# A change to a kernel

A Trainium2 kernel in raw Bass. Each change is traced through the code before it is run; then its result is given, and at the end why.

## The inputs

From the reference program:

~~~python
kernel_name = 'mk_rec_standalone_d1_rec_r8_67ad18'
~~~

The reference program's inputs, by name, type and shape:

~~~text
r_coords: float32 [2048, 10, 2]
r_region_idx: int32 [2048, 10]
r_poi_idx: int32 [2048, 10]
r_car_idx: int32 [2048]
r_week_idx: int32 [2048]
r_time_idx: int32 [2048]
L0_rec_region_tbl: float32 [1250, 8]
L0_rec_poi_tbl: float32 [64, 4]
L0_rec_car_tbl: float32 [62500, 16]
L0_rec_week_tbl: float32 [7, 3]
L0_rec_time_tbl: float32 [1440, 8]
L0_rec_W_rp: float32 [12, 32]
L0_rec_b_rp: float32 [32]
L0_rec_W_co: float32 [2, 8]
L0_rec_b_co: float32 [8]
L0_rec_conv_w: float32 [3, 40, 32]
L0_rec_conv_b: float32 [32]
L0_rec_Wih0: float32 [1024, 59]
L0_rec_Whh0: float32 [1024, 256]
L0_rec_bih0: float32 [1024]
L0_rec_bhh0: float32 [1024]
L0_rec_Wih1: float32 [1024, 256]
L0_rec_Whh1: float32 [1024, 256]
L0_rec_bih1: float32 [1024]
L0_rec_bhh1: float32 [1024]
L0_rec_W1: float32 [256, 512]
L0_rec_b1: float32 [512]
L0_rec_W2: float32 [512, 1024]
L0_rec_b2: float32 [1024]
L0_rec_W3: float32 [1024, 512]
L0_rec_b3: float32 [512]
~~~

## The kernel

This version passes the check below. Parts that the changes do not touch are left out, as marked.

~~~python
from contextlib import ExitStack
import concourse.bass as bass
from concourse import mybir
F32 = mybir.dt.float32
F32R = mybir.dt.float32r
F16 = mybir.dt.float16
BF16 = mybir.dt.bfloat16
I32 = mybir.dt.int32
ALU = mybir.AluOpType
ACT = mybir.ActivationFunctionType
AX = mybir.AxisListType
P = 128
NCOL = 512
GATE_I, GATE_F, GATE_G, GATE_O = range(4)
GATE_ORDER = (GATE_I, GATE_G, GATE_F, GATE_O)
HI, LO = 0, 1
DMA = 16
EXP_ONE = 1 << 23
EXP_MASK = 0x7F800000
EXP_LEAST = 121 * EXP_ONE
SCALE_FROM = (127 + 14 + 127) * EXP_ONE
UNSCALE_BY = 14 * EXP_ONE
PAIR = 2
PAIR_WIN = 4
HOT_STEPS = 6
class Cell:
    def __init__(self, layer, t, counts, bank0, before, slots=None, first=False, last=False, batch=None,
                 x_part=None):
        self.layer, self.t, self.first, self.last = layer, t, first, last
        self.batch, self.x_part = batch, x_part
        self.left = None
        self.leaves = False
        self.opening = False
        self.opens_f = layer == 0 and isinstance(t, int) and t == 1
        self.tile, self.half, self.rec, self.split = counts
        self.bank0 = bank0
        self.before = before
        self.read_slot, self.write_slot = slots if slots else ((t + 1) % 2, t % 2)
        self.gates = [g for g in GATE_ORDER if not (first and g == GATE_F)]
    def place(self, j, g):
        return j * len(self.gates) + self.gates.index(g)
    def bank(self, j, g):
        return (self.bank0 + self.place(j, g)) % 4
class Base:
    def __init__(self, n, steps, reg):
        self.batch = n
        tiles, halves = 8 * steps - 2, 2 * steps
        self.tiles, self.halves, self.recs = reg(n * tiles), reg(n * halves), reg(n * (halves - 2))
    def tile(self, t):
        return self.tiles + (8 * t - 2 if t else 0)
    def counts(self, layer, t):
        rec = self.recs + (2 * t - 2 if t else 0)
        return self.tile(t), self.halves + 2 * t, rec, (self.halves if layer == 0 else self.recs) + 2 * t
def plain(v):
    return v
def make_cell(base, layer, t, bank0, before, last_t):
    x_part = {(0, 0): 0, (0, 1): 1, (0, 2): 1}.get((layer, t))
    return Cell(layer, t, base.counts(layer, t), bank0, before, first=(t == 0), last=(layer == 1 and t == last_t),
                batch=base.batch, x_part=x_part)
def opening_cells(steps):
    base = Base(0, steps, plain)
    first = make_cell(base, 0, 0, 0, None, steps - 1)
    first.opening = True
    second = make_cell(base, 0, 1, 6 % 4, (0, base.tile(1)), steps - 1)
    second.x_part = None
    return first, second
def stages(eng, nbatch, steps):
    snap = eng.snap
    last_t = steps - 1
    tiles = 8 * steps - 2
    def cell(base, layer, t, bank0, before):
        return "cell", make_cell(base, layer, t, bank0, before, last_t)
    def body(n, following):
        reg = plain if isinstance(n, int) else snap
        base = Base(n, steps, reg)
        bank = 14 % 4
        yield cell(base, 1, 0, bank, (0, base.tile(2)))
        bank = (bank + 6) % 4
        yield cell(base, 0, 2, bank, (1, base.tile(1)))
        yield cell(base, 1, 1, bank, (0, base.tile(3)))
        yield cell(base, 0, 3, bank, (1, base.tile(2)))
        yield "turn", n, 1
        yield "conv", n, 1
        yield cell(base, 1, 2, bank, (0, base.tile(4)))
        with eng.Fori(0, steps - 6) as u:
            t = snap(u + 4)
            even, odd = snap(t % 2), snap((u + 1) % 2)
            tile, half = snap(base.tiles + u * 8 + 22), snap(base.halves + u * 2 + 6)
            rec = snap(base.recs + u * 2 + 4)
            yield "cell", Cell(0, t, (tile + 8, half + 2, rec + 2, half + 2), bank, (1, tile), slots=(odd, even),
                               batch=n, x_part=2)
            yield "cell", Cell(1, None, (tile, half, rec, rec + 2), bank, (0, tile + 16), slots=(even, odd))
        yield cell(base, 0, last_t - 1, bank, (1, base.tile(last_t - 2)))
        if following:
            yield "turn", n + 1, 0
            yield "turn_emb", n + 1
        yield cell(base, 1, last_t - 2, bank, (0, base.tile(last_t)))
        yield cell(base, 0, last_t, bank, (1, base.tile(last_t - 1)))
        if following:
            yield "conv", n + 1, 0
            yield "emb_gates", n + 1, 0
        upper = cell(base, 1, last_t - 1, bank, (0, base.tiles + tiles))
        upper[1].leaves = following
        yield upper
        before = (0, base.tiles + tiles)
        if following:
            yield "emb_gates", n + 1, 1
            after = Base(n + 1, steps, reg)
            opening = cell(after, 0, 0, bank, (1, base.tile(last_t)))
            opening[1].left = upper[1]
            yield opening
            bank = (bank + 6) % 4
            before = (0, after.tile(1))
            yield "emb_gates", n + 1, 2
            yield cell(base, 1, last_t, bank, before)
            yield cell(after, 0, 1, bank, (1, base.tiles + tiles))
        else:
            yield cell(base, 1, last_t, bank, (1, base.tile(last_t)))
        yield "head", n
    assert tiles * 2 % 4 == 0 and steps > 6
    with eng.Fori(0, nbatch - 1) as n:
        yield from body(n, True)
    yield from body(nbatch - 1, False)
def build(nc, d):
    B, T, _ = d["r_coords"].shape
    REG, D_REG = d["region_tbl"].shape
    POI, D_POI = d["poi_tbl"].shape
    CAR, D_CAR = d["car_tbl"].shape
    WEEK, D_WEEK = d["week_tbl"].shape
    TIME, D_TIME = d["time_tbl"].shape
    D_RP = d["W_rp"].shape[1]
    D_CO = d["W_co"].shape[1]
    TAPS, D_NV, D_CONV = d["conv_w"].shape
    D_FEAT = D_REG + D_POI + 2
    D_EMB = D_CAR + D_WEEK + D_TIME
    D_X = D_CONV + D_EMB
    GATES, H = d["Whh0"].shape
    HK = H // P
    M = GATES // P
    D1, D2, D3 = d["W1"].shape[1], d["W2"].shape[1], d["W3"].shape[1]
    K1, K2, O = D1 // P, D2 // P, D3 // P
    STEPS = T - TAPS + 1
    NB = B // NCOL
    GR = NCOL // P
    TT = P // D_CONV
    CH = STEPS // TT
    WIN = (TT + TAPS - 1)
    KF = WIN * D_FEAT
    KP = PAIR_WIN * D_FEAT
    Q = 32
    HALF = NCOL // 2
    assert HK == 2 and M == 8 and CH == 2 and D_RP + D_CO == D_NV and D_CONV == Q and D_EMB <= Q
    assert POI & (POI - 1) == 0 and TT == 2 * PAIR and PAIR_WIN == PAIR + TAPS - 1 and HOT_STEPS == WIN
    assert K1 == 4 and K2 == 8 and O == 4
    with ExitStack() as ctx:
        def sb(name, shape, dt, stack=ctx):
            return stack.enter_context(nc.sbuf_tensor(name, shape, dt))
        def sem(name):
            return ctx.enter_context(nc.semaphore(name))
# ... lines 160 to 165 left out
        feat = sb("feat", [P, GR, T, D_FEAT], F32)
        emb = sb("emb", [P, GR, 4, Q], F32)
        feat_t = sb("feat_t", [KF, CH, NCOL], F32)
        relu_part = sb("relu_part", [P, NCOL], F32)
# ... lines 170 to 195 left out
        with ExitStack() as early:
            poi_all = sb("poi_all", [POI, NCOL, T], I32, early)
            poi_hot = sb("poi_hot", [POI, NCOL, HOT_STEPS], BF16, early)
            PAD = (WIN - 1) * D_FEAT
# ... lines 200 to 207 left out
            poi_number = sb("poi_number", [POI, 1], F32, early)
        x_in = sb("x_in", [3 * Q, STEPS, NCOL], F32R)
        emb_gates = sb("emb_gates", [P, M, NCOL], F32)
        gates, cell_c, tanh_c, h_part = [], [], [], []
        def layer_buffers(layer):
            gates.append(sb(f"gates{layer}", [P, HK, 4, NCOL], F32))
            cell_c.append(sb(f"cell_c{layer}", [P, HK, NCOL], F32))
            tanh_c.append(sb(f"tanh_c{layer}", [P, HK, NCOL], F32))
            h_part.append(sb(f"h_part{layer}", [P, 2, 2, HK, NCOL], F16))
# ... lines 217 to 235 left out
        acc = ctx.enter_context(nc.psum_tensor("acc", [P, 4, NCOL], F32))
        aux = ctx.enter_context(nc.psum_tensor("aux", [P, 4, NCOL], F32))
# ... lines 238 to 244 left out
        w1_in, w2_in, b2_in, w3_in, b3_in = (sem("w1_in"), [sem("w2_in0"), sem("w2_in1")], sem("b2_in"), sem("w3_in"),
                                             sem("b3_in"))
        rows_first_in, rows_in = sem("rows_first_in"), [sem("rows0_in"), sem("rows1_in")]
        emb_rows_in = sem("emb_rows_in")
        zeroed, proj_zeroed = sem("zeroed"), sem("proj_zeroed")
        ident_zero, ident_ready = sem("ident_zero"), sem("ident_ready")
# ... lines 251 to 258 left out
        wx_acc, wx_hi_put, wx_lo_put = sem("wx_acc"), sem("wx_hi_put"), sem("wx_lo_put")
        emb_copied = sem("emb_copied")
        band_acc, band_put = sem("band_acc"), sem("band_put")
        w1_turned, w1_put = sem("w1_turned"), sem("w1_put")
# ... lines 263 to 274 left out
        def both(name):
            return [sem(f"{name}{layer}") for layer in range(2)]
        gate_acc, gate_act = both("gate_acc"), both("gate_act")
        gate_sum = sem("gate_sum")
        ig_done, fc_done, c_done, tanh_c_done = both("ig_done"), both("fc_done"), both("c_done"), both("tanh_c_done")
# ... lines 280 to 283 left out
        OPENING_TILES = 6
        OWN_STEPS = (WIN, T - WIN)
        tables = {"region": d["region_tbl"], "poi": d["poi_tbl"], "car": d["car_tbl"],
                  "week": d["week_tbl"], "time": d["time_tbl"]}
        EMB_PARTS = [[(j, g, i) for i, g in enumerate((GATE_I, GATE_G, GATE_O))] for j in range(HK)]
        EMB_PARTS.append([(j, GATE_F, 2 * j) for j in range(HK)])
        EMB_BEFORE = (0, 3, 6)
        QUARTERS = [(k, q) for k in range(HK) for q in range(2)]
        WH_BANKS = ((0, 1, 2, 3), (2, 0, 1, 3), (0, 1, 2, 3))
        acc_read = (gate_sum, gate_act[1])
        PAIR_DMAS = 3 * PAIR * 2
        def x_count(part, n):
            return ((n * 3 + PAIR_DMAS) * DMA, (n * 3 * (TT - 1) + PAIR_DMAS) * DMA, (n + 1) * (3 * TT * DMA))[part]
        def is_first(n):
            return isinstance(n, int) and n == 0
        def rows_count(n, c):
            if c == 0:
                return (n * (2 * GR * WIN) + GR * (WIN - PAIR_WIN)) * DMA
            return (n + 1) * (2 * GR * (T - WIN) * DMA)
        def chunk_of(n, c):
            return n * CH + c + 1
        block = ctx.enter_context(nc.Block())
        def put_x(eng, t, rows, chunk_cols, cols, put):
            for q, part in enumerate((conv_hi, conv_lo, conv_hi)):
                eng.dma_start(x_in[q * Q:(q + 1) * Q, t, cols].bitcast(F32),
                              part[rows, :, :].rearrange("p c n -> p (c n)")[:, chunk_cols].bitcast(F32)
                              ).then_inc(put, DMA)
        def put_pair(eng, s):
            for k in range(PAIR):
                for half in range(2):
                    row = (half * PAIR + k) * D_CONV
                    put_x(eng, s * PAIR + k, slice(row, row + D_CONV), slice(s * HALF, (s + 1) * HALF),
                          slice(half * HALF, (half + 1) * HALF), x_put[s])
        @block.sync
        def _(sp):
            def load(out, src, loaded):
                sp.dma_start(out, src, allow_slow_non_contiguous=True).then_inc(loaded, DMA)
            def load_rows(k):
                load(idx_raw[k][:, :, :].rearrange("p (n g) t -> p n g t", g=GR),
                     d[f"r_{k}_idx"].rearrange("(n p g) t -> p n g t", p=P, g=GR), idx_in[k])
            load_rows("region")
            for k in ("car", "week", "time"):
                load(idx_raw[k][:, :, 0].rearrange("p (n g) -> p n g", g=GR),
                     d[f"r_{k}_idx"].rearrange("(n p g) -> p n g", p=P, g=GR), idx_in[k])
            load(w1_nat[:, :, :], d["W1"].rearrange("(a p) n -> p a n", p=P), w1_in)
            load(w1_t[:, :, H], d["b1"].rearrange("(k p) -> p k", p=P), w1_in)
            w2_rows = d["W2"].rearrange("(k p) n -> p k n", p=P)
            load(w2[:, :, 0:D2 // 2], w2_rows[:, :, 0:D2 // 2], w2_in[0])
            load(w_nat[0][:, :, :], d["Whh0"].rearrange("(m p) k -> p m k", p=P), w_in[0])
            load(w2[:, :, D2 // 2:D2], w2_rows[:, :, D2 // 2:D2], w2_in[1])
            load(w3[:, :, :], d["W3"].rearrange("(k p) n -> p k n", p=P), w3_in)
            for i, k in ((1, "Wih1"), (2, "Whh1")):
                load(w_nat[i][:, :, :], d[k].rearrange("(m p) k -> p m k", p=P), w_in[i])
            load_rows("poi")
            for s in range(2):
                sp.wait_ge(conv_hi_put, s + 1)
                sp.wait_ge(conv_lo_put, s + 1)
                put_pair(sp, s)
            out_rows = d["out"].rearrange("(n p g) o -> p n g o", p=P, g=GR)
            for stage in stages(sp, NB, STEPS):
                kind = stage[0]
                if kind == "conv":
                    n, c = stage[1:]
                    sp.wait_ge(conv_hi_put, chunk_of(n, c) + 1)
                    sp.wait_ge(conv_lo_put, chunk_of(n, c) + 1)
                    for k in range(TT):
                        t = c * TT + k
                        put_x(sp, t, slice(k * D_CONV, (k + 1) * D_CONV), slice(c * NCOL, (c + 1) * NCOL),
                              slice(0, NCOL), x_put[0 if t == 0 else c + 1])
                elif kind == "head":
                    n = stage[1]
                    for g in range(GR):
                        sp.wait_ge(y_put, n * GR + g + 1)
                        sp.dma_start(out_rows[:, n, g, :], y[:, g, :]).then_inc(y_out, DMA)
                    sp.wait_ge(y_out, (n + 1) * GR * DMA)
                    sp.sem_inc(y_free, 1)
            sp.wait_ge(y_out, NB * GR * DMA)
        @block.gpsimd
        def _(pool):
            nc.gpsimd.memset(proj_t[:, :], 0.0).then_inc(proj_zeroed, 1)
            nc.gpsimd.memset(ident[:, :], 0.0).then_inc(ident_zero, 1)
            pool.wait_ge(ident_zero, 1)
            nc.gpsimd.affine_select(out=ident[:, :], in_=ident[:, :], compare_op=ALU.not_equal, fill=1.0,
                                    base=0, pattern=[[-1, P]], channel_multiplier=1).then_inc(ident_ready, 1)
            nc.gpsimd.iota(poi_number[:, :], pattern=[[0, 1]], base=0, channel_multiplier=1,
                           allow_small_or_imprecise_dtypes=True).then_inc(number_ready, 1)
            nc.gpsimd.memset(wx_rep[:, :, 3:7, D_EMB:Q], 0.0).then_inc(wx_copied, 1)
            nc.gpsimd.memset(emb[:, :, 0, D_EMB:Q], 0.0).then_inc(zeroed, 1)
            pool.wait_ge(zeroed, 1)
            for n in range(NB):
                def gather(k, out, g, t, landed):
                    pool.indirect_dma_start(out, None, tables[k],
                                            bass.IndirectOffsetOnAxis(ap=idx[k][:, n * GR + g, t:t + 1], axis=0)
                                            ).then_inc(landed, DMA)
                def gather_steps(begin, end, poi, landed):
                    for t in range(begin, end):
                        for g in range(GR):
                            gather("region", feat[:, g, t, 0:D_REG], g, t, landed)
                            if poi:
                                gather("poi", feat[:, g, t, D_REG:D_REG + D_POI], g, t, landed)
                def copy_coords():
                    nc.gpsimd.tensor_copy(feat[:, :, :, D_REG + D_POI:D_FEAT],
                                          coords[:, n * GR:(n + 1) * GR, :].rearrange("p g (t c) -> p g t c", c=2)
                                          ).then_inc(coords_put, 1)
                def gather_emb():
                    for g in range(GR):
                        gather("car", emb[:, g, 0, 0:D_CAR], g, 0, emb_rows_in)
                        gather("week", emb[:, g, 0, D_CAR:D_CAR + D_WEEK], g, 0, emb_rows_in)
                        gather("time", emb[:, g, 0, D_CAR + D_WEEK:D_EMB], g, 0, emb_rows_in)
                if n == 0:
                    pool.wait_ge(idx_ready, 1)
                    gather_steps(0, PAIR_WIN, False, rows_first_in)
                    pool.wait_ge(coords_in, DMA)
                    copy_coords()
                    pool.wait_ge(idx_ready, 4)
                    gather_emb()
                    gather_steps(PAIR_WIN, WIN, False, rows_in[0])
                    pool.wait_ge(idx_ready, 5)
                    gather_steps(WIN, T, True, rows_in[1])
                else:
                    for c in range(CH):
                        pool.wait_ge(turned[c], n)
                    copy_coords()
                    gather_steps(0, WIN, True, rows_in[0])
                    pool.wait_ge(emb_turned, n)
                    gather_emb()
                    gather_steps(WIN, T, True, rows_in[1])
                    pool.wait_ge(emb_rows_in, (n + 1) * (3 * GR * DMA))
                    nc.gpsimd.tensor_copy(emb[:, :, 1:4, :],
                                          emb[:, :, 0, :].unsqueeze(2).to_broadcast([P, GR, 3, Q])
                                          ).then_inc(emb_copied, 1)
        @block.scalar
        def _(act):
            def load(out, src, loaded):
                act.dma_start(out, src, allow_slow_non_contiguous=True).then_inc(loaded, DMA)
            nc.scalar.preload_act_table(ACT.Sigmoid)
            act.wait_ge(proj_zeroed, 1)
            load(proj_t[0:D_RP, PAD:PAD + D_REG + D_POI], d["W_rp"].rearrange("i o -> o i"), proj_in)
            load(proj_t[D_RP:D_NV, PAD + D_REG + D_POI:PAD + D_FEAT], d["W_co"].rearrange("i o -> o i"), proj_in)
            load(conv_w[:, :, :], d["conv_w"].rearrange("k i o -> i k o"), proj_in)
            load(proj_bias[0:D_RP, 0], d["b_rp"], proj_in)
            load(proj_bias[D_RP:D_NV, 0], d["b_co"], proj_in)
            for k in range(TT):
                load(conv_b[k * D_CONV:(k + 1) * D_CONV, 0], d["conv_b"], proj_in)
            load(poi_all[:, :, :].rearrange("k b t -> k (b t)"),
                 d["r_poi_idx"][0:NCOL, :].rearrange("(a b) t -> a (b t)", a=1).partition_broadcast(POI)[:, 0, :],
                 poi_all_in)
            load(poi_tbl[:, :], d["poi_tbl"], poi_tbl_in)
            load(wx_nat[:, :, 0:D_X], d["Wih0"].rearrange("(m p) k -> p m k", p=P), wx_in)
            load(coords[:, :, :].rearrange("p (n g) x -> p n g x", g=GR),
                 d["r_coords"].rearrange("(n p g) t c -> p n g (t c)", p=P, g=GR), coords_in)
            load(b2_col[:, :], d["b2"].rearrange("(k p) -> p k", p=P), b2_in)
            def put_w12(m):
                bank = acc[:, (m + 2) % 4, :]
                act.wait_ge(w12_acc, m + 1)
                nc.scalar.copy(w12_t[:, m, 0:H], bank[:, 0:H]).then_inc(w12_put, 1)
                nc.scalar.activation(w12_t[:, m, H:H + 1], bank[:, H:H + 1], ACT.Identity,
                                     bias=b2_col[:, m:m + 1]).then_inc(w12_put, 1)
            def put_wh_hi(i):
                for a, (k, q) in enumerate(QUARTERS):
                    act.wait_ge(wh_acc, 4 * i + a + 1)
                    nc.scalar.copy(wh[:, i, HI, k, q * NCOL:(q + 1) * NCOL], aux[:, WH_BANKS[i][a], :]
                                   ).then_inc(wh_hi_put, 1)
            def put_wx_hi():
                for b in range(4):
                    act.wait_ge(wx_acc, b + 1)
                    out, rows = (wx, 3 * Q) if b < 2 else (we, 4 * Q)
                    nc.scalar.copy(out[0:rows, b % 2 * NCOL:(b % 2 + 1) * NCOL], aux[0:rows, b, :]
                                   ).then_inc(wx_hi_put, 1)
            def put_head_t(o):
                act.wait_ge(head_t_acc, o + 1)
                nc.scalar.copy(head_t[:, o, :], acc[:, o, 0:H + 1]).then_inc(head_t_put, 1)
            def put_turned(out, source, ready, count, put):
                act.wait_ge(ready, count)
                nc.scalar.copy(out, source).then_inc(put, 1)
            def elu_parts(chunk, cols):
                act.wait_ge(conv_acc, chunk + 1)
                if is_first(chunk):
                    act.wait_ge(band_put, 3)
                else:
                    act.wait_ge(conv_lo_put, chunk)
                nc.scalar.activation(neg_part[:, cols], aux[:, 3, cols], ACT.Relu,
# ... lines 466 to 471 left out
            def emb_tanhs(n, source):
                act.wait_ge(emb_turned, n + 1)
                if not is_first(n):
                    act.wait_ge(emb_ready, n * 2)
                nc.scalar.activation(emb_tanh[:, :], source, ACT.Tanh).then_inc(emb_act, 1)
            def put_emb_gates(n, part):
                for i, (j, g, bank) in enumerate(EMB_PARTS[part]):
                    act.wait_ge(emb_gates_acc, n * M + EMB_BEFORE[part] + i + 1)
                    nc.scalar.copy(emb_gates[:, g * HK + j, :], aux[:, bank, :]).then_inc(emb_gates_put, 1)
            def cell_acts(s):
                layer = s.layer
                for j in range(HK):
                    if layer == 1:
                        act.wait_ge(h_done[1], ahead + s.half + j - 1)
                    for g in s.gates:
                        count = s.tile + s.place(j, g) + 1
                        if layer == 0 and not s.opening:
                            act.wait_ge(gate_sum, count)
                            source = gates[0][:, j, g, :]
                        else:
                            act.wait_ge(gate_acc[layer], count)
                            source = acc[:, s.bank(j, g), :]
                        m = g * HK + j
                        nc.scalar.activation(gates[layer][:, j, g, :], source,
                                             ACT.Tanh if g == GATE_G else ACT.Sigmoid,
                                             bias=gate_bias[:, layer, m:m + 1],
                                             scale=unscale[:, layer, m:m + 1]).then_inc(gate_act[layer], 1)
                    act.wait_ge(c_done[layer], s.half + j + 1)
                    nc.scalar.activation(tanh_c[layer][:, j, :], cell_c[layer][:, j, :], ACT.Tanh
                                         ).then_inc(tanh_c_done[layer], 1)
            act.wait_ge(wx_in, DMA)
            for k, first_col, copies, width in ((0, 0, 3, D_CONV), (3, D_CONV, 4, D_EMB)):
                nc.scalar.copy(wx_rep[:, :, k:k + copies, 0:width],
                               wx_nat[:, :, first_col:first_col + width].unsqueeze(2)
                               .to_broadcast([P, M, copies, width])).then_inc(wx_copied, 1)
            for b in range(2):
                act.wait_ge(w1_turned, b + 1)
# ... lines 509 to 513 left out
            load(b3_row[:, :], d["b3"].rearrange("(a n) -> a n", a=1).partition_broadcast(P)[:, 0, :], b3_in)
            act.wait_ge(b2_in, DMA)
            for m in range(4):
                put_w12(m)
# ... lines 518 to 533 left out
            act.wait_ge(bias_ready, 1)
            first, second = opening_cells(STEPS)
            cell_acts(first)
            for part in range(3):
# ... lines 538 to 541 left out
            cell_acts(second)
            for stage in stages(act, NB, STEPS):
                kind = stage[0]
                if kind == "turn":
# ... lines 546 to 556 left out
        def _(dve):
# ... lines 558 to 560 left out
            def indices(i, k, rows):
                dve.wait_ge(idx_in[k], DMA)
                raw = idx_raw[k]
                wrap = idx_wrap[:, :, 0:raw.shape[2]]
# ... lines 565 to 573 left out
            def row_scales(layer, matrices, steps):
                for i in matrices:
                    dve.wait_ge(w_in[i], DMA)
                    nc.vector.tensor_reduce(row_max[:, i, :], w_nat[i][:, :, :], AX.X, ALU.max,
                                            apply_absolute_value=True).then_inc(prep, 1)
                steps += len(matrices)
                dve.wait_ge(prep, steps)
                if len(matrices) == 2:
                    nc.vector.tensor_tensor(row_max[:, 1, :], row_max[:, 1, :], row_max[:, 2, :], ALU.max
                                            ).then_inc(prep, 1)
                    steps += 1
                    dve.wait_ge(prep, steps)
                bits = exp_bits[:, layer, :]
                nc.vector.tensor_scalar(bits, row_max[:, layer, :].bitcast(I32), EXP_MASK, None,
                                        ALU.bitwise_and).then_inc(prep, 1)
                dve.wait_ge(prep, steps + 1)
                nc.vector.tensor_scalar(bits, bits, float(EXP_LEAST), None, ALU.max).then_inc(prep, 1)
                dve.wait_ge(prep, steps + 2)
                nc.vector.tensor_scalar(row_scale[:, layer, :].bitcast(I32), bits, -1.0, float(SCALE_FROM),
                                        ALU.mult, ALU.add).then_inc(prep, 1)
                nc.vector.tensor_scalar(unscale[:, layer, :].bitcast(I32), bits, float(-UNSCALE_BY), None,
                                        ALU.add).then_inc(prep, 1)
                dve.wait_ge(prep, steps + 4)
                if layer == 0:
                    dve.wait_ge(ident_ready, 1)
                nc.vector.tensor_tensor(diag[layer][:, :, :], ident[:, :].unsqueeze(1).to_broadcast([P, M, P]),
                                        row_scale[:, layer, :].unsqueeze(2).to_broadcast([P, M, P]), ALU.mult
                                        ).then_inc(diag_ready, 1)
            def put_wh_lo(i):
                for a, (k, q) in enumerate(QUARTERS):
                    cols = slice(q * NCOL, (q + 1) * NCOL)
                    dve.wait_ge(wh_hi_put, 4 * i + a + 1)
                    nc.vector.tensor_tensor(wh[:, i, LO, k, cols], aux[:, WH_BANKS[i][a], :], wh[:, i, HI, k, cols],
                                            ALU.subtract).then_inc(wh_lo_put, 1)
            def put_wx_lo():
                for b in range(4):
                    out, rows = (wx, 3 * Q) if b < 2 else (we, 4 * Q)
                    cols = slice(b % 2 * NCOL, (b % 2 + 1) * NCOL)
                    dve.wait_ge(wx_hi_put, b + 1)
                    nc.vector.tensor_tensor(out[2 * Q:rows, cols], aux[2 * Q:rows, b, :],
                                            out[2 * Q:rows, cols].bitcast(F32), ALU.subtract).then_inc(wx_lo_put, 1)
            def put_band():
                dve.wait_ge(band_acc, 2)
                nc.vector.tensor_copy(conv_band[:, :], aux[0:KF, 0, 0:P]).then_inc(band_put, 1)
                nc.vector.tensor_tensor(conv_bias[:, :], aux[:, 1, 0:1], conv_b[:, :], ALU.add).then_inc(band_put, 1)
                dve.wait_ge(band_put, 2)
                nc.vector.tensor_scalar(conv_bias_neg[:, :], conv_bias[:, :], -1.0, None, ALU.mult
                                        ).then_inc(band_put, 1)
            def poi_one_hot():
                clamped = poi_all[:, :, 0:HOT_STEPS]
                dve.wait_ge(poi_all_in, DMA)
                nc.vector.tensor_scalar(clamped, clamped, float(-POI), float(POI - 1), ALU.max, ALU.min
                                        ).then_inc(poi_step, 1)
                dve.wait_ge(poi_step, 1)
                nc.vector.tensor_scalar(clamped, clamped, POI - 1, None, ALU.bitwise_and).then_inc(poi_step, 1)
                dve.wait_ge(poi_step, 2)
                dve.wait_ge(number_ready, 1)
                nc.vector.tensor_scalar(poi_hot[:, :, :], clamped, poi_number[:, 0:1], None, ALU.is_equal
                                        ).then_inc(poi_hot_ready, 1)
                dve.wait_ge(poi_tbl_in, DMA)
                rest = poi_tbl
                for k in range(3):
                    nc.vector.tensor_copy(poi_part[:, k, :], rest[:, :] if k == 0 else poi_rest[:, k - 1, :]
                                          ).then_inc(poi_hot_ready, 1)
                    if k < 2:
                        dve.wait_ge(poi_hot_ready, k + 2)
                        nc.vector.tensor_tensor(poi_rest[:, k, :], rest[:, :] if k == 0 else poi_rest[:, k - 1, :],
                                                poi_part[:, k, :], ALU.subtract).then_inc(poi_step, 1)
                        dve.wait_ge(poi_step, k + 3)
            def put_poi():
                dve.wait_ge(poi_acc, 1)
                part_rows = aux[:, 0, 0:GR * HOT_STEPS * 3 * D_POI].rearrange("p (r s) -> p r s", s=3 * D_POI)
                nc.vector.tensor_copy(poi_sum[:, :, :], part_rows[:, :, 2 * D_POI:3 * D_POI]).then_inc(poi_step, 1)
                dve.wait_ge(poi_step, 5)
                nc.vector.tensor_tensor(poi_sum[:, :, :], poi_sum[:, :, :], part_rows[:, :, D_POI:2 * D_POI],
                                        ALU.add).then_inc(poi_step, 1)
                dve.wait_ge(poi_step, 6)
                nc.vector.tensor_tensor(feat[:, :, 0:HOT_STEPS, D_REG:D_REG + D_POI],
                                        poi_sum[:, :, :].rearrange("p (g t) f -> p g t f", g=GR),
                                        part_rows[:, :, 0:D_POI].rearrange("p (g t) f -> p g t f", g=GR),
                                        ALU.add).then_inc(poi_put, 1)
# ... lines 655 to 675 left out
            def split_emb(n):
                dve.wait_ge(emb_act, n + 1)
                nc.vector.tensor_copy(emb_in[:, :], emb_tanh[:, :]).then_inc(emb_step, 1)
                dve.wait_ge(emb_step, n + 1)
                for q in (1, 3):
                    rows = slice(q * Q, (q + 1) * Q)
                    nc.vector.tensor_tensor(emb_in[rows, :], emb_tanh[rows, :], emb_in[rows, :].bitcast(F32),
                                            ALU.subtract).then_inc(emb_ready, 1)
            def add_embeddings(s, j, g):
                dve.wait_ge(gate_acc[0], s.tile + s.place(j, g) + 1)
                nc.vector.tensor_tensor(gates[0][:, j, g, :], acc[:, s.bank(j, g), :], emb_gates[:, g * HK + j, :],
                                        ALU.add).then_inc(gate_sum, 1)
            def sums(s, j):
                dve.wait_ge(emb_gates_put, s.batch * M + EMB_BEFORE[j + 1])
                for g in s.gates:
                    add_embeddings(s, j, g)
            def update_c(s, layer, j):
                tile = s.tile + j * len(s.gates)
                c = cell_c[layer][:, j, :]
                i_gate, f_gate, g_gate = (gates[layer][:, j, g, :] for g in (GATE_I, GATE_F, GATE_G))
                if layer == 0 and not s.first:
                    if s.opens_f:
                        dve.wait_ge(emb_gates_put, (s.batch + 1) * M)
                    for g in s.gates[0:-1]:
                        add_embeddings(s, j, g)
                dve.wait_ge(gate_act[layer], tile + 2)
                if s.first:
                    nc.vector.tensor_tensor(c, i_gate, g_gate, ALU.mult).then_inc(c_done[layer], 1)
                else:
                    nc.vector.tensor_tensor(ig[:, j, :], i_gate, g_gate, ALU.mult).then_inc(ig_done[layer], 1)
                if not s.first:
                    if layer == 0:
                        add_embeddings(s, j, GATE_O)
                    dve.wait_ge(gate_act[layer], tile + 3)
                    nc.vector.tensor_tensor(c, f_gate, c, ALU.mult).then_inc(fc_done[layer], 1)
                    dve.wait_ge(ig_done[layer], s.rec + (j + 1))
                    dve.wait_ge(fc_done[layer], s.rec + (j + 1))
                    nc.vector.tensor_tensor(c, c, ig[:, j, :], ALU.add).then_inc(c_done[layer], 1)
            def update_h(s, layer, j):
                split = s.split + j
                o_gate, th = gates[layer][:, j, GATE_O, :], tanh_c[layer][:, j, :]
                dve.wait_ge(gate_act[layer], s.tile + (j + 1) * len(s.gates))
                dve.wait_ge(tanh_c_done[layer], s.half + (j + 1))
                if s.last:
# ... lines 720 to 734 left out
            def cell(s):
                layer = s.layer
                if s.first and layer == 0:
                    if not s.opening:
                        sums(s, 0)
                    if s.left is not None:
                        update_h(s.left, 1, 1)
                    update_c(s, layer, 0)
                    if not s.opening:
                        sums(s, 1)
                    update_c(s, layer, 1)
                    update_h(s, layer, 0)
                    update_h(s, layer, 1)
                elif layer == 0:
# ... lines 749 to 751 left out
                    update_h(s, layer, 1)
                else:
                    update_c(s, layer, 0)
                    update_h(s, layer, 0)
                    update_c(s, layer, 1)
                    if not s.leaves:
                        update_h(s, layer, 1)
            indices(0, "region", REG)
# ... lines 760 to 768 left out
            row_scales(1, (1, 2), 5)
            dve.wait_ge(bias_loaded, 4 * DMA)
            nc.vector.tensor_tensor(gate_bias[:, :, :], bias_in[:, :, 0, :], bias_in[:, :, 1, :],
                                    ALU.add).then_inc(bias_ready, 1)
# ... lines 773 to 779 left out
            dve.wait_ge(head_acc, HK + 1)
            dve.wait_ge(b3_in, DMA)
            nc.vector.tensor_tensor(b_head[:, :], acc[:, 2, :], b3_row[:, :], ALU.add).then_inc(head_bias_put, 1)
            dve.wait_ge(emb_rows_in, 3 * GR * DMA)
            nc.vector.tensor_copy(emb[:, :, 1:4, :], emb[:, :, 0, :].unsqueeze(2).to_broadcast([P, GR, 3, Q])
                                  ).then_inc(emb_copied, 1)
            split_emb(0)
            first, second = opening_cells(STEPS)
            cell(first)
            put_wh_lo(2)
            elu(1, slice(0, HALF), (0, slice(HALF, NCOL)), ())
            cell(second)
            for stage in stages(dve, NB, STEPS):
                kind = stage[0]
                if kind == "turn_emb":
                    split_emb(stage[1])
                elif kind == "conv":
                    n, c = stage[1:]
                    if c == 0:
                        free = [(i, x_count(i, n - 1)) for i in (0, 1)]
                    else:
                        free = []
                    elu(chunk_of(n, c), slice(0, NCOL), (c, slice(0, NCOL)), free)
# ... lines 803 to 812 left out
        def _(pe):
            def product_w12(m):
                pe.wait_ge(w2_in[m // 4], DMA)
                if m >= 4:
                    pe.wait_ge(w12_put, 2 * (m - 3))
                for k in range(K1):
                    mm = nc.tensor.matmul(acc[:, (m + 2) % 4, 0:H + 1], w2[:, k, m * P:(m + 1) * P], w1_t[:, k, :],
                                          start=(k == 0), stop=(k == K1 - 1))
                mm.then_inc(w12_acc, 1)
            def turn_wh(i, free):
                layer = 0 if i == 0 else 1
                pe.wait_ge(w_in[i], DMA)
                pe.wait_ge(diag_ready, layer + 1)
                for a, (k, q) in enumerate(QUARTERS):
                    pe.wait_ge(*free[a])
                    for b in range(4):
                        m = 4 * q + b
                        mm = nc.tensor.matmul(aux[:, WH_BANKS[i][a], b * P:(b + 1) * P],
                                              w_nat[i][:, m, k * P:(k + 1) * P], diag[layer][:, m, :],
                                              start=True, stop=True)
                    mm.then_inc(wh_acc, 1)
            def turn_wx():
                pe.wait_ge(wx_copied, 3)
                for b in range(4):
                    first_copy, copies = (0, 3) if b < 2 else (3, 4)
                    pe.wait_ge(wh_lo_put, b + 1)
                    for i in range(4):
                        m = b % 2 * 4 + i
                        mm = nc.tensor.matmul(aux[0:copies * Q, b, i * P:(i + 1) * P],
                                              wx_rep[:, m, first_copy:first_copy + copies, :]
                                              .rearrange("p c k -> p (c k)"), diag[0][:, m, :],
                                              start=True, stop=True)
                    mm.then_inc(wx_acc, 1)
            def band():
                pe.wait_ge(proj_in, (5 + TT) * DMA)
                for s in range(TT):
                    for k in range(TAPS):
                        at = PAD - (s + k) * D_FEAT
                        mm = nc.tensor.matmul(aux[0:KF, 0, s * D_CONV:(s + 1) * D_CONV], proj_t[:, at:at + KF],
                                              conv_w[:, k, :], start=(k == 0), stop=(k == TAPS - 1))
                mm.then_inc(band_acc, 1)
# ... lines 854 to 858 left out
            def poi_rows():
                pe.wait_ge(wx_lo_put, 1)
                pe.wait_ge(poi_hot_ready, 4)
                hot = poi_hot[:, :, :].rearrange("k (p g) t -> k g t p", g=GR)
                for g in range(GR):
                    for t in range(HOT_STEPS):
                        at = (g * HOT_STEPS + t) * 3 * D_POI
                        mm = nc.tensor.matmul(aux[:, 0, at:at + 3 * D_POI], hot[:, g, t, :],
                                              poi_part[:, :, :].rearrange("k s f -> k (s f)"), start=True, stop=True)
                mm.then_inc(poi_acc, 1)
            def product_head_t(o):
                if o == 0:
                    pe.wait_ge(w12_put, 2 * K2)
                    pe.wait_ge(w3_in, DMA)
                for k in range(K2):
                    mm = nc.tensor.matmul(acc[:, o, 0:H + 1], w3[:, k, o * P:(o + 1) * P], w12_t[:, k, :],
                                          start=(k == 0), stop=(k == K2 - 1))
                mm.then_inc(head_t_acc, 1)
            def turn_head():
                pe.wait_ge(head_t_put, O)
                for a in range(HK):
                    for o in range(O):
                        mm = nc.tensor.transpose(acc[:, a, o * P:(o + 1) * P], head_t[:, o, a * P:(a + 1) * P],
                                                 ident[:, :])
                    mm.then_inc(head_acc, 1)
                for o in range(O):
                    mm = nc.tensor.matmul(acc[:, 2, o * P:(o + 1) * P],
                                          head_t[:, o, H:H + 1].to_broadcast([P, P]), ident[:, :],
                                          start=True, stop=True)
                mm.then_inc(head_acc, 1)
            def turn_steps(bank, begin, steps, done):
                for g in range(GR):
                    mm = nc.tensor.transpose(aux[0:steps * D_FEAT, bank, g * P:(g + 1) * P],
                                             feat[:, g, begin:begin + steps, :].rearrange("p t f -> p (t f)"),
                                             ident[:, :])
                mm.then_inc(done, 1)
            def turn_emb(out):
                for g in range(GR):
                    mm = nc.tensor.transpose(out[:, g * P:(g + 1) * P],
                                             emb[:, g, :, :].rearrange("p q f -> p (q f)"), ident[:, :])
                mm.then_inc(emb_turned, 1)
            def conv_pair(s):
                for half in range(2):
                    mm = nc.tensor.matmul(aux[half * 2 * D_CONV:(half + 1) * 2 * D_CONV, 3, 0:HALF],
                                          conv_band[0:KP, 0:2 * D_CONV], feat_t[0:KP, s, half * HALF:(half + 1) * HALF],
                                          start=True, stop=True)
                mm.then_inc(conv_acc, 1)
            def emb_product(n, part):
                for j, g, bank in EMB_PARTS[part]:
                    m = g * HK + j
                    nc.tensor.matmul(aux[:, bank, :], we[:, m * P:(m + 1) * P], emb_in[:, :],
                                     start=True, stop=True).then_inc(emb_gates_acc, 1)
            def cell(s):
                layer = s.layer
                own_w = 2 * layer
                if s.x_part is not None:
                    pe.wait_ge(x_put[s.x_part], x_count(s.x_part, s.batch))
                for j in range(HK):
                    for g in s.gates:
# ... lines 918 to 929 left out
                        elif place >= 4:
                            pe.wait_ge(acc_read[layer], s.tile + (place - 3))
                        else:
                            before_layer, before_end = s.before
                            if isinstance(before_end, int) and before_layer == 0 and before_end == OPENING_TILES:
                                pe.wait_ge(gate_act[0], before_end + (place - 3))
                            else:
                                pe.wait_ge(acc_read[before_layer], before_end + (place - 3))
                        if layer == 0:
# ... lines 939 to 951 left out
                        if not s.first:
                            for c in range(HK):
                                if opens:
                                    pe.wait_ge(h_done[layer], s.half + (c - 1 + (ahead if layer == 1 else 0)))
                                for a, b in ((HI, HI), (HI, LO), (LO, HI)):
                                    mm = nc.tensor.matmul(bank, wh[:, own_w, a, c, rows],
                                                          h_part[layer][:, s.read_slot, b, c, :],
                                                          start=False, stop=(c == HK - 1 and a == LO))
                        mm.then_inc(gate_acc[layer], 1)
            pe.wait_ge(ident_ready, 1)
            pe.wait_ge(w1_in, 2 * DMA)
            for k in range(K1):
                for a in range(HK):
# ... lines 965 to 978 left out
            product_head_t(1)
            pe.wait_ge(rows_first_in, GR * PAIR_WIN * DMA)
            pe.wait_ge(coords_put, 1)
            pe.wait_ge(poi_put, 1)
# ... lines 983 to 991 left out
            turn_head()
            pe.wait_ge(emb_copied, 1)
            turn_emb(acc[:, 3, :])
            pe.wait_ge(emb_ready, 2)
            first, second = opening_cells(STEPS)
            cell(first)
            for part in range(3):
                pe.wait_ge(wh_lo_put, 8) if part == 0 else pe.wait_ge(emb_gates_put, EMB_BEFORE[part])
                emb_product(0, part)
            turn_wh(2, [(emb_gates_put, M)] * 3 + [(wh_lo_put, 8)])
            pe.wait_ge(rows_in[0], rows_count(0, 0))
            pe.wait_ge(wh_lo_put, 9)
            turn_steps(0, PAIR, PAIR_WIN, turned[0])
# ... lines 1005 to 1008 left out
            for stage in stages(pe, NB, STEPS):
                kind = stage[0]
                if kind == "turn":
                    n, c = stage[1:]
                    pe.wait_ge(rows_in[c], rows_count(n, c))
                    pe.wait_ge(coords_put, n + 1)
                    turn_steps(c, c * TT, WIN, turned[c])
                elif kind == "turn_emb":
                    n = stage[1]
                    pe.wait_ge(emb_copied, n + 1)
                    turn_emb(aux[:, 2, :])
                elif kind == "emb_gates":
# ... lines 1021 to 1034 left out
                elif kind == "head":
                    n = stage[1]
                    for c in range(HK):
                        pe.wait_ge(h_done[1], n * (HK * STEPS) + (ahead + HK * STEPS + c - 1))
                        for g in range(GR):
                            for a, b in ((HI, HI), (HI, LO), (LO, HI)):
# ... lines 1041 to 1045 left out
_PREFIX = "L0_rec_"
_OUT = (2048, 512)
def kernel(**inputs):
# ... lines 1049 to 1054 left out
    for name, value in inputs.items():
        a = _np.ascontiguousarray(value)
        arrays[f"in_{name}"] = a
        tensors[name.replace(_PREFIX, "")] = nc.dram_tensor(f"in_{name}", a.shape, _mybir.dt.from_np(a.dtype),
                                                            kind="ExternalInput").ap()
    tensors["out"] = nc.dram_tensor("out_0", _OUT, _mybir.dt.from_np(_np.dtype("float32")),
# ... lines 1061 to 1064 left out
~~~

## The check

Each version is built for the chip and then run in the instruction-level simulator with its race detector on. The run must end, and the outputs must be finite and agree with the reference within bounds. A version can fail by a data race, a semaphore race, a deadlock, NaN or inf, wrong values, a read of memory that it has not written, or a refusal by the build. The simulator fills memory that was never written with NaN and refuses most reads of bytes that still belong to an earlier tile.

## Change 1, to the kernel above

~~~diff
--- before.py
+++ after.py
@@ -370,8 +370,22 @@
             nc.gpsimd.memset(wx_rep[:, :, 3:7, D_EMB:Q], 0.0).then_inc(wx_copied, 1)
             nc.gpsimd.memset(emb[:, :, 0, D_EMB:Q], 0.0).then_inc(zeroed, 1)
             pool.wait_ge(zeroed, 1)
+            def pace(n, cells):
+                base = Base(n - 1, STEPS, plain)
+                for layer, t in cells:
+                    begin, tiles = (base.tile(t), 8) if t < STEPS else (Base(n, STEPS, plain).tile(t - STEPS),
+                                                                        6 if t == STEPS else 8)
+                    for k in range(tiles):
+                        yield layer, begin + k + 1
             for n in range(NB):
+                tiles = None
+                def wait_tile():
+                    if tiles is not None:
+                        at = next(tiles, None)
+                        if at is not None:
+                            pool.wait_ge(gate_acc[at[0]], at[1])
                 def gather(k, out, g, t, landed):
+                    wait_tile()
                     pool.indirect_dma_start(out, None, tables[k],
                                             bass.IndirectOffsetOnAxis(ap=idx[k][:, n * GR + g, t:t + 1], axis=0)
                                             ).then_inc(landed, DMA)
@@ -404,9 +418,12 @@
                     for c in range(CH):
                         pool.wait_ge(turned[c], n)
                     copy_coords()
+                    tiles = pace(n, [(1, 2), (0, 4), (1, 3), (0, 5), (1, 4), (0, 6)])
                     gather_steps(0, WIN, True, rows_in[0])
+                    tiles = None
                     pool.wait_ge(emb_turned, n)
                     gather_emb()
+                    tiles = pace(n, [(1, 5), (0, 7), (1, 6), (0, 8)])
                     gather_steps(WIN, T, True, rows_in[1])
                     pool.wait_ge(emb_rows_in, (n + 1) * (3 * GR * DMA))
                     nc.gpsimd.tensor_copy(emb[:, :, 1:4, :],
~~~

### Trace

1. The diff, hunk by hunk.
 - Hunk 1 adds `pace(n, cells)`, a generator of (layer, count) pairs, and `wait_tile()`, which makes the gpsimd queue wait on `gate_acc[layer]`. `gather` now calls it before each `indirect_dma_start`. It touches semaphores `gate_acc[0]` and `gate_acc[1]` and no buffer.
 - Hunk 2 sets, for n >= 1, `tiles = pace(...)` over six cells before `gather_steps(0, WIN, ...)`, then `tiles = None` before `gather_emb()`, then `tiles = pace(...)` over four cells before `gather_steps(WIN, T, ...)`. The buffers are the same as before: `feat` and `emb`.

2. Constants. `TT = P // D_CONV` = 128 // 32 = 4, `CH` = 2, so STEPS = 8. `PAIR_WIN == PAIR + TAPS - 1` gives 4 = 2 + TAPS - 1, so TAPS = 3, T = 10 and WIN = 6. GR = 4 and NB = 2048 / 512 = 4. The last step is 7. Per batch and layer there are 8 * 8 - 2 = 62 tiles.

3. Python scoping. Does `wait_tile` see the reassigned `tiles`? It closes over the `tiles` of the enclosing gpsimd function, and hunk 2 assigns in that same function, so the newest generator is used. At n = 0 `tiles` stays None and no wait is emitted. `pace` is defined before the loop and takes n as a parameter. `next(tiles, None)` ends quietly. This closes.

4. Number of waits against number of gathers. The first section issues 6 steps * 4 groups * 2 tables = 48 gathers, and the pace yields 6 * 8 = 48 pairs. The second issues 4 * 4 * 2 = 32 gathers, and the pace yields 8 + 8 + 8 + 6 = 30, the 6 coming from `6 if t == STEPS`. The last two gathers are unpaced, which is harmless.

5. Counts for n = 1. `Base(0, 8, plain).tile(t)` is 8t - 2. Cell (1, 2) begins at 14, so the waits are `gate_acc[1]` >= 15 to 22. Cell (0, 4) begins at 30: 31 to 38 on `gate_acc[0]`. Cell (0, 6) begins at 46: 47 to 54. Cell (1, 5) begins at 38: 39 to 46 on `gate_acc[1]`. Cell (0, 8) becomes `Base(1, ...).tile(0)` = 62: 63 to 68. These match the counts that the cells use: `make_cell` takes its tile from the same `base.tile(t)`, the cells in the loop, (0,4) among them, take `base.tiles + u * 8 + 22` (8 more for layer 0), which gives the same count, and `mm.then_inc(gate_acc[layer], 1)` fires once per tile.

6. Could the new wait be a semaphore race? The only printed increment of `gate_acc` is the one in the PE's `cell`. The Trainium skill states that matmuls start and complete in program order, so the count rises monotonically from one engine. No clear is printed. This suspicion closes.

7. Does the first section block? The PE stage order in body 0, from `stages`, is: (1,0), (0,2), (1,1), (0,3), turn(0,1), conv, (1,2), then the loop with u = 0 and 1: (0,4), (1,3), (0,5), (1,4); then (0,6), then `yield "turn", n + 1, 0`, `yield "turn_emb", n + 1`, then (1,5), (0,7), conv, emb_gates part 0, (1,6), and later the opening cell (0,0) of batch 1.
 The PE stops at turn(1,0) on `pe.wait_ge(rows_in[c], rows_count(n, c))`, which needs (48 + 8) * 16 = 896, that is, all 48 gathers of batch 1. The last of those waits for `gate_acc[0]` >= 54, the final tile of (0,6), which is ahead of turn(1,0) in the PE's stream. Do those cells need anything from the gpsimd queue's later work? turn(0,1) needs rows of batch 0, gathered in the n = 0 pass. The first section closes without a cycle.

8. `gather_emb` in batch 1. It waits for `emb_turned` >= 1, incremented by the opening `turn_emb(acc[:, 3, :])`. `tiles` is None there, so the 12 embedding gathers are issued with no new wait. This part closes.

9. Does the second section block? The gpsimd order is:
 - `tiles = pace(n, [(1, 5), (0, 7), (1, 6), (0, 8)])`
 - `gather_steps(WIN, T, True, rows_in[1])`
 - `pool.wait_ge(emb_rows_in, ...)`
 - `nc.gpsimd.tensor_copy(emb[:, :, 1:4, :], ...).then_inc(emb_copied, 1)`
 So the copy that raises `emb_copied` sits behind all the paced gathers. The first of these waits on `gate_acc[1]` >= 39, the first tile of cell (1,5).

10. Who needs `emb_copied`? The PE at `turn_emb`, n = 1, executes `pe.wait_ge(emb_copied, n + 1)`, that is >= 2. The vector engine's opening copy raises it to 1, and the gpsimd copy of the n = 1 pass is the printed source of the second increment. In `stages` this entry comes before `yield cell(base, 1, last_t - 2, ...)`, which is cell (1,5).
 The value of `gate_acc[1]` at that point: cell (1,0) gives 6 and cells (1,1) to (1,4) give 32, in total 38. The opening cells are both layer 0 and add nothing. The gpsimd queue waits for 39.

11. Could something break the loop? The PE cannot reach cell (1,5) past its own unmet wait. The gpsimd sequencer cannot reach the copy past its unmet wait, as both are in one instruction stream. The vector engine's `turn_emb` branch is `split_emb(stage[1])`, which waits for `emb_act`, and that waits for `emb_turned`, downstream of the blocked PE. Before the change these 32 gathers had no wait on PE progress, so the copy could be reached while the PE was stopped. A few vector-engine lines are left out (803 to 812), but the stage branch for `turn_emb` is printed and raises no `emb_copied`. The cycle stands: PE waits for `emb_copied` >= 2; gpsimd waits for `gate_acc[1]` >= 39.

12. Remaining places. The last three cells of the pace, (0,7), (1,6) and (0,8), lie even later than the same PE wait. Added waits cannot remove an ordering, and no access is moved, so they open no race. Operands of the gathers are unchanged, and no space is added.

13. Weighing. The cycle does not depend on timing: at n = 1 each of two in-order streams waits for an increment placed after the other's wait. It occurs in the first batch transition, before any output of batch 0, since the head comes after. The forecast is that the run stops in a deadlock between the gpsimd queue and the PE.

Verdict before the run: it deadlocks (chance of passing: 3 in 100).

### Result

The version deadlocked.

~~~text
DeadlockException: Deadlock detected!
simulate(): machine quiescent with 16 timeline(s) still parked — deadlock:
  Core 0: PL waits for PE, PE waits for PL.
  The program has branches, so an instruction said to be still to come may never run.
  Core 0: PL is stuck at I-672 (RegisterMove, just before kernel.py:389): gate_acc1 (Sem182) is 38 and must be >= 39. PE I-4685 (Matmult, kernel.py:965) adds 1 on each pass of its loop, and PE is stuck in that loop at I-5547; 107 more instructions would add to it.
  Core 0: PE is stuck at I-5547 (Matmult, kernel.py:914): emb_copied (Sem146) is 1 and must be >= 2. PL I-797 (TensorCopy, kernel.py:429) would add 1, but comes 64 instructions a
~~~

## Trying a fix

Steps 9 to 11 found this cycle. PL's stuck wait, `gate_acc1` 38 of 39, is the first tile of cell (1,5); PE's, `emb_copied` 1 of 2, is `turn_emb` before that cell. The copy must precede the second paced section. The message is cut after "64 instructions a".

~~~diff
--- before.py
+++ after.py
@@ -424,10 +424,10 @@
                     pool.wait_ge(emb_turned, n)
                     gather_emb()
-                    tiles = pace(n, [(1, 5), (0, 7), (1, 6), (0, 8)])
-                    gather_steps(WIN, T, True, rows_in[1])
                     pool.wait_ge(emb_rows_in, (n + 1) * (3 * GR * DMA))
                     nc.gpsimd.tensor_copy(emb[:, :, 1:4, :],
                                           emb[:, :, 0, :].unsqueeze(2).to_broadcast([P, GR, 3, Q])
                                           ).then_inc(emb_copied, 1)
+                    tiles = pace(n, [(1, 5), (0, 7), (1, 6), (0, 8)])
+                    gather_steps(WIN, T, True, rows_in[1])
         @block.scalar
         def _(act):
~~~

The copy now needs only `emb_turned` and the 12 unpaced gathers, so `turn_emb` is released before the wait for 39. The earlier write to `emb` still follows `emb_turned` >= n, and its sources have landed. The second section's last wait, 68 at n = 1, is the opening cell of batch 1, ahead of `turn(1, 1)`, which needs those rows. No count or space changes. A second hidden cycle looks unlikely. Chance of passing: 93 in 100.

The patched version passed the check.

The pass bears out steps 9 to 11; the patched version was not run on a chip. The patch cures the cycle and keeps both paced sections.

"needs only `emb_turned` and the 12 unpaced gathers" is false: the copy also stands behind the first section, whose last wait is 54 at n = 1.

Against the kernel before the change, the late gathers no longer overlap the embedding gathers' landing. The pace alone already asks for this: its wait for 39 at n = 1 is met only after `turn_emb`, which needs the copy. The printed lines show no second place to mend.

## Why change 1 failed

A queue cannot pass its own unmet wait, so an increment behind that wait cannot release the other side. The rule comes from the code and the message. Before the change, the late gathers waited for no gate tile, which let the Pool queue reach its copy.

The kernel would hang on a chip too (not run): both waits are real semaphore waits, and the Trainium skill's page on debugging hangs lists unsatisfiable semaphore waits as a cause.

The trace in hindsight. The trace's forecast was right, and steps 9 to 11 decided it. Step 7's claim that the first section gets through is borne out: both queues reached later waits in the failing run, and the patched version passes with that section unchanged. Step 11 left a doubt over left-out vector lines; the message settles it by naming the Pool copy as the instruction that would add the missing 1. Its remark that `emb_act` lies downstream of `emb_turned` rests on `emb_tanhs`, whose call in the scalar queue's stage loop is left out; the finding does not need it.

To carry over. When waits on another engine's progress are added to a queue to pace it, list every increment that stands behind them on that queue and check that the paced-on engine does not need one of these, directly or through another queue, before it reaches the awaited count.
